# A change to a kernel

A Trainium2 kernel in Tile. Each change is traced through the code before it is run; then its result is given, and at the end why.

## The kernel

This version passes the check below. Parts that the changes do not touch are left out, as marked.

~~~python
# ... lines 1 to 3 stand in the diff
import concourse.tile as tile
from concourse import mybir
from concourse._compat import with_exitstack
from concourse.masks import make_identity
F32 = mybir.dt.float32
F32R = mybir.dt.float32r
AF = mybir.ActivationFunctionType
ALU = mybir.AluOpType
AX = mybir.AxisListType
PSUM = bass.MemoryType.PSUM
DRAM = bass.MemoryType.DRAM
P = 128
T = 512
GROUP = 8
HEADS = 8
D = 32
QUAD = 4
KG = HEADS * D // P
EPS = 1e-5
def group_norm_scales(nc, small, psum, tag, stats, gmat, eps_t):
    out = []
    for k in range(stats.shape[1]):
        mv = small.tile([P, 2], F32, name="gn_mv")
        nc.vector.bn_aggr(mv, stats[:, k, :, :].rearrange("p a s -> p (a s)"))
        ps = psum.tile([P, T], F32, name="gn_mean_ps", tag=tag)
        nc.tensor.matmul(ps[:, 0:1], lhsT=gmat, rhs=mv[:, 0:1], start=True, stop=True)
        sc = small.tile([P, 2], F32, name="gn_sc", bufs=4)
        nc.vector.tensor_copy(sc[:, 0:1], ps[:, 0:1])
        d = small.tile([P, 1], F32, name="gn_d")
        nc.vector.tensor_sub(d, mv[:, 0:1], sc[:, 0:1])
        e = small.tile([P, 1], F32, name="gn_e")
        nc.vector.scalar_tensor_tensor(e, d, d, mv[:, 1:2], ALU.mult, ALU.add)
        ps2 = psum.tile([P, T], F32, name="gn_var_ps", tag=tag)
        nc.tensor.matmul(ps2[:, 0:1], lhsT=gmat, rhs=e, start=True, stop=True)
        sd = small.tile([P, 1], F32, name="gn_sd")
        nc.scalar.activation(sd, ps2[:, 0:1], AF.Sqrt, bias=eps_t)
        nc.vector.reciprocal(sc[:, 1:2], sd)
        out.append(sc)
    return out
class Slots:
    def __init__(self):
        self.now = 0
        self.waiting = []
    def start(self, slot, gen):
        self.waiting.append([slot, gen])
    def run(self):
        for entry in list(self.waiting):
            if entry[0] <= self.now:
                try:
                    entry[0] = self.now + (next(entry[1]) or 1)
# ... lines 54 to 64 stand in the diff
    KD = DI // P
    R = w["W_dtT"].shape[0]
    NP = w["W_xpT"].shape[1]
    N = (NP - R) // 2
    HID = w["W1T"].shape[1]
# ... lines 70 to 91 stand in the diff
        return t
    def load_vec(name, src, k):
        t = wp.tile([P, k], F32, name=name)
        nc.sync.dma_start(t, src.rearrange("(k p) -> p k", p=P))
        return t
    gamma = load_vec("gamma", w["gamma"], KC)
    beta = load_vec("beta", w["beta"], KC)
    w_in = load_rows("w_in", w["W_inT"], KC)
    conv_w = wp.tile([P, KD, TAPS], F32, name="conv_w")
    nc.sync.dma_start(conv_w, w["conv_w"].rearrange("(k p) o t -> p k (o t)", p=P))
    conv_b = load_vec("conv_b", w["conv_b"], KD)
    w_xp = load_rows("w_xp", w["W_xpT"], KD)
    b_dt = load_vec("b_dt", w["b_dt"], KD)
# ... lines 105 to 111 stand in the diff
    b_1 = load_vec("b_1", w["b1"], KH)
    w_2 = load_rows("w_2", w["W2T"], KH)
    b_2 = load_vec("b_2", w["b2"], KC)
# ... lines 115 to 453 stand in the diff
        self.v = pool.tile([groups, P, L // P, P], F32, name="v_dram")
        self.x = pool.tile([groups, P, L], F32, name="x_dram")
    def image(self, b):
        return self.x[b * KG : (b + 1) * KG].rearrange("g c t -> (g c) t")
def load_stack(nc, dst, src, which):
    src = src.rearrange("s c h t -> s c (h t)")
    dst = dst.rearrange("p h t -> p (h t)").bitcast(F32)
    for i in range(2):
        if which:
            nc.sync.dma_start(dst[2 * i * D : 2 * (i + 1) * D, :], src.rearrange("s c x -> (s c) x"))
        else:
            for j in range(2):
                nc.sync.dma_start(dst[(2 * i + j) * D : (2 * i + j + 1) * D, :], src[i])
@with_exitstack
def attention_block(ctx, tc, b, stats, consts, w, out, scratch, range_t):
    nc = tc.nc
    ident, gmat, _, eps_t = consts
    C, L = out.shape
    KC = C // P
    NT = L // T
# ... lines 474 to 476 left out
    wp = ctx.enter_context(tc.tile_pool(name=f"l1w{b}", bufs=1))
    ps_s = ctx.enter_context(tc.tile_pool(name=f"l1pss{b}", bufs=2, space=PSUM))
    ps_a = ctx.enter_context(tc.tile_pool(name=f"l1psa{b}", bufs=1, space=PSUM))
    ps_2 = ctx.enter_context(tc.tile_pool(name=f"l1ps2{b}", bufs=1, space=PSUM))
    ps_o = ctx.enter_context(tc.tile_pool(name=f"l1pso{b}", bufs=1, space=PSUM))
# ... lines 482 to 486 left out
    p1 = ctx.enter_context(tc.tile_pool(name=f"l1p1{b}", bufs=1))
    p2 = ctx.enter_context(tc.tile_pool(name=f"l1p2{b}", bufs=2))
    kp = ctx.enter_context(tc.tile_pool(name=f"l1k{b}", bufs=NT + 1))
    ep = ctx.enter_context(tc.tile_pool(name=f"l1e{b}", bufs=6))
    keys = {}
# ... lines 492 to 503 left out
        with tc.tile_pool(name=f"l1p{b}", bufs=2) as pp:
# ... lines 505 to 528 left out
                halves = pp.tile([P, 2, KC, T], F32R, name="halves")
# ... lines 530 to 573 left out
    tiles = {}
# ... lines 575 to 601 left out
    def values(s):
        i, c = divmod(s, NC)
        g = i // NT
        if c == 0:
            tiles[i].po = ps_o.tile([P, T], F32, name="po")
        for h in range(4):
            nc.tensor.matmul(
                tiles[i].po[h * D : (h + 1) * D, :],
                lhsT=v[:, c, g * P + h * D : g * P + (h + 1) * D],
                rhs=todo[s].e[h // 2][:, h % 2, :],
                start=(c == 0),
                stop=(c == NC - 1),
            )
        del todo[s]
# ... lines 616 to 620 left out
            tile_.acc = ps_a.tile([P, 2, T], F32, name="acc")
# ... lines 622 to 625 left out
        acc, acc_p = tile_.acc, tile_.acc_p
# ... lines 627 to 642 left out
        acc = p1.tile([P, 3, T], F32, name="acc_sb")
        nc.vector.tensor_copy(acc[:, 0:2, :], d.acc)
        nc.vector.tensor_add(acc[:, 2, :], d.acc_2, d.acc_p[:, 0, :])
        po = p1.tile([P, T], F32, name="po_sb")
# ... lines 647 to 650 left out
        ps = ps_2.tile([P, T], F32, name="sums_ps", tag="a2")
# ... lines 652 to 657 left out
        nc.scalar.activation(res, res, AF.Identity, bias=b_qkv[:, 2 * KC + g : 2 * KC + g + 1])
        yield
        at = b * KG * NT + i
# ... lines 661 to 671 left out
    with tc.manual_schedule():
        logits(0)
        s = 0
        while s <= S or side.waiting:
# ... lines 676 to 698 left out
    ps = ctx.enter_context(tc.tile_pool(name="range_ps", bufs=1, space=PSUM))
# ... lines 700 to 714 left out
def attention_any_range(ctx, tc, consts, w, out, scratch):
    nc = tc.nc
    ident = consts[0]
    groups, _, L = scratch.x.shape
    B, C, _ = out.shape
    NT = L // T
# ... lines 721 to 723 left out
    p1 = ctx.enter_context(tc.tile_pool(name="g1", bufs=1))
    p2 = ctx.enter_context(tc.tile_pool(name="g2", bufs=2))
    ps = ctx.enter_context(tc.tile_pool(name="gps", bufs=2, space=PSUM))
# ... lines 727 to 731 left out
    with tc.For_i(0, groups, 1) as g:
# ... lines 733 to 737 left out
        bias = p1.tile([P, 1], F32, name="g_bias")
        nc.vector.tensor_copy(bias, bv.rearrange("p b g -> p (b g)")[:, bass.ds(g, 1)])
        with tc.For_i(0, NT, 1) as t:
# ... lines 741 to 745 left out
            for h in range(4):
# ... lines 747 to 764 left out
                po = ps.tile([2 * D, T], F32, name="g_po", bufs=1)
# ... lines 766 to 773 left out
                r = p2.tile([D, T], F32, name="g_r")
                nc.vector.reciprocal(r, po[D : 2 * D, :])
                nc.vector.tensor_mul(o[h * D : (h + 1) * D, :], po[0:D, :], r)
            nc.vector.scalar_tensor_tensor(o, o, bias, x, ALU.add, ALU.add)
            nc.sync.dma_start(out[bass.ds(g, 1), :, bass.ds(t * T, T)].rearrange("o c t -> (o c) t"), o)
@with_exitstack
def conv_preact_kernel(ctx: ExitStack, tc: tile.TileContext, x: bass.AP, w: dict, out: bass.AP):
    nc = tc.nc
    B, C, L = x.shape
    KC = C // P
    NT = L // T
    const = ctx.enter_context(tc.tile_pool(name="const", bufs=1))
    ident = const.tile([P, P], F32, name="ident")
    make_identity(nc, ident)
    gmat = const.tile([P, P], F32, name="gmat")
    nc.sync.dma_start(gmat, w["group_mean"])
    lnmat = const.tile([P, P], F32, name="lnmat")
    nc.vector.memset(lnmat, 1.0 / C)
    eps_t = const.tile([P, 1], F32, name="eps_t")
    nc.vector.memset(eps_t, EPS)
# ... lines 794 to 810 stand in the diff
def kernel(**inputs):
    import concourse.bacc as bacc
    import numpy as np
    from concourse.bass_utils import run_bass_kernel_spmd
    given = {n: np.asarray(a) for n, a in inputs.items()}
    B, C, H, W = given["x"].shape
    arrays = {"x": given["x"].reshape(B, C, H * W)}
    for name in ("gamma", "beta", "conv_w", "conv_b", "b_dt", "D", "b1", "b2"):
        arrays[name] = given[f"L0_conv_{name}"]
    for name in ("W_in", "W_xp", "W_dt", "W_out", "W1", "W2"):
        arrays[f"{name}T"] = given[f"L0_conv_{name}"].T
    arrays["qkv_wT"] = given["L1_conv_qkv_w"].T
    arrays["qkv_b"] = given["L1_conv_qkv_b"]
    qkv = np.arange(3 * C).reshape(3 * KG, 4, D)
    qkv[: 2 * KG] = qkv[: 2 * KG].transpose(0, 2, 1).reshape(2 * KG, 4, D)
    for name in ("qkv_wT", "qkv_b"):
        arrays[name] = arrays[name][..., qkv.reshape(-1)]
    arrays["group_mean"] = np.kron(np.eye(P // GROUP), np.ones((GROUP, GROUP))).astype(np.float32) / GROUP
    A_log = given["L0_conv_A_log"]
    R, (DI, N) = given["L0_conv_W_dt"].shape[1], A_log.shape
    arrays["A_log"] = A_log.reshape(-1, P // QUAD, QUAD, N // QUAD, QUAD).transpose(1, 4, 0, 2, 3).reshape(P, -1)
    arrays["sum4"] = np.kron(np.eye(P // QUAD), np.ones((QUAD, 1))).astype(np.float32)
    order = np.arange(P).reshape(P // QUAD, QUAD).T.reshape(-1)
# ... lines 834 to 837 left out
    pick = np.zeros((64 + R + 2 * N, N // QUAD, P // QUAD, QUAD), np.float32)
# ... lines 839 to 852 left out
~~~

## The check

Each version is built for the chip and then run in the instruction-level simulator with its race detector on. The run must end, and the outputs must be finite and agree with the reference within bounds. A version can fail by a data race, a semaphore race, a deadlock, NaN or inf, wrong values, a read of memory that it has not written, or a refusal by the build. The simulator fills memory that was never written with NaN and refuses most reads of bytes that still belong to an earlier tile. Tile gives a tile its slot at its first write; tiles of one tag take their slots in the order in which the code first writes them, while other ready work may be reordered; a deadlock over slots is found when the kernel is built. The race detector takes semaphore waits and drains, with what follows from them, as order. Queue order serves between TensorE's matmuls and transposes, except in the row-tile case below; on another engine it does not order a compute instruction's write after an earlier compute instruction's read, whatever the distance. It also counts as data races, when nothing orders them, two engines on one PSUM bank and 32-partition quadrant, reads included; two matmuls from different row tiles of one tiling mode into one bank and quadrant; and two Pool instructions in which different Q7 cores both read or both write the same 16 partitions, the cores being counted from each operand's start partition. A wait on an engine's compute instruction covers its earlier compute instructions. Most reads of SBUF or PSUM bytes last written under another tensor's name are refused, padding included.

## Change 1, to the kernel above

~~~diff
--- before.py
+++ after.py
@@ -1,3 +1,4 @@
+import heapq
 import math
 from contextlib import ExitStack
 import concourse.bass as bass
@@ -54,11 +55,148 @@
                 except StopIteration:
                     self.waiting.remove(entry)
         self.now += 1
+class Ring:
+    def __init__(self, pool, shape, name, bufs, dtype=F32, free=False):
+        self.make = lambda: pool.tile(shape, dtype, name=name, tag=name, bufs=bufs)
+        self.bufs, self.free = bufs, free
+        self.asked = 0
+        self.given = []
+class Buf:
+    def __init__(self, ring=None, parts=1, tile=None):
+        self.ring, self.parts, self.tile = ring, parts, tile
+        self.left, self.free, self.given = 0, 0.0, False
+    def __getitem__(self, part):
+        return (self, part)
+class Plan:
+    HANDOVER = 0.2
+    TABLE = 1.3
+    TABLES = {"exp": "natural_log_exp_and_others", "gelu": "gelu_and_others", "silu": "silu_and_others"}
+    class Task:
+        pass
+    def __init__(self, nc):
+        self.nc = nc
+        self.tasks = []
+        self.writer, self.readers = {}, {}
+    @staticmethod
+    def keys(items):
+        for item in items:
+            if isinstance(item, Buf):
+                for part in range(item.parts):
+                    yield item, part
+            else:
+                yield item
+    def add(self, engine, due, cost, emit, reads=(), writes=(), tables=(), lands=0.0):
+        task = Plan.Task()
+        task.engine, task.due, task.cost, task.emit = engine, due, cost, emit
+        task.tables, task.lands, task.at = tables, lands, len(self.tasks)
+        deps = set()
+        reads, writes = list(self.keys(reads)), list(self.keys(writes))
+        for key in reads:
+            deps.add(self.writer.get(key))
+        for key in writes:
+            deps.add(self.writer.get(key))
+            deps.update(self.readers.get(key, ()))
+        for key in reads:
+            self.readers.setdefault(key, []).append(task)
+        for key in writes:
+            self.writer[key], self.readers[key] = task, []
+        deps -= {None, task}
+        task.deps, task.behind = len(deps), []
+        task.ready, task.start = 0.0, None
+        for dep in deps:
+            dep.behind.append(task)
+        task.bufs = list({id(b): b for b, _ in reads + writes}.values())
+        for buf in task.bufs:
+            if buf.ring and not buf.left:
+                buf.turn = buf.ring.asked
+                buf.ring.asked += 1
+            buf.left += 1
+        self.tasks.append(task)
+    def room(self, task, now):
+        for buf in task.bufs:
+            ring = buf.ring
+            if not ring or buf.given:
+                continue
+            if not ring.free and len(ring.given) < buf.turn:
+                return False
+            if len(ring.given) >= ring.bufs:
+                old = ring.given[-ring.bufs]
+                if old.left or old.free > now:
+                    return False
+        return True
+    def order(self):
+        waiting = {}
+        for task in self.tasks:
+            waiting.setdefault(task.engine, [])
+            if not task.deps:
+                waiting[task.engine].append(task)
+        free = dict.fromkeys(waiting, 0.0)
+        times, now = [0.0], 0.0
+        table = None
+        out = []
+        dues = sorted(self.tasks, key=lambda task: task.due)
+        oldest = 0
+        while len(out) < len(self.tasks):
+            now = heapq.heappop(times)
+            while times and times[0] <= now:
+                heapq.heappop(times)
+            for engine, tasks in waiting.items():
+                if free[engine] > now:
+                    continue
+                while dues[oldest].start is not None and oldest + 1 < len(dues):
+                    oldest += 1
+                best = None
+                for task in tasks:
+                    if task.ready <= now and task.due <= dues[oldest].due + HORIZON:
+                        rank = (task.due + (SWITCH if task.tables and table not in task.tables else 0), task.at)
+                        if (best is None or rank < best[0]) and self.room(task, now):
+                            best = rank, task
+                if best is None:
+                    continue
+                task = best[1]
+                tasks.remove(task)
+                out.append(task)
+                task.table = None
+                end = now + task.cost
+                if task.tables and table not in task.tables:
+                    table = task.table = task.tables[0]
+                    end += self.TABLE
+                task.start = now
+                free[engine] = end
+                done = end + task.lands
+                heapq.heappush(times, end)
+                heapq.heappush(times, now)
+                task.new = [buf for buf in task.bufs if buf.ring and not buf.given]
+                for buf in task.new:
+                    buf.ring.given.append(buf)
+                    buf.given = True
+                for buf in task.bufs:
+                    buf.left -= 1
+                    buf.free = max(buf.free, done + self.HANDOVER)
+                    if not buf.left:
+                        heapq.heappush(times, buf.free)
+                for other in task.behind:
+                    other.deps -= 1
+                    other.ready = max(other.ready, done + (0 if other.engine == engine else self.HANDOVER))
+                    if not other.deps:
+                        waiting[other.engine].append(other)
+                        heapq.heappush(times, other.ready)
+        return out
+    def issue(self):
+        for task in self.order():
+            if task.table:
+                self.nc.scalar.preload_act_table_set(self.TABLES[task.table])
+            for buf in task.new:
+                buf.tile = buf.ring.make()
+            task.emit()
+SWITCH = 10
+HORIZON = 24
 @with_exitstack
-def mamba_block(ctx, tc, b, x, stats_in, stats_out, consts, w, out):
+def mamba_stage(ctx, tc, xs, stats_out, consts, w, outs):
     nc = tc.nc
     ident, gmat, lnmat, eps_t = consts
-    C, L = x.shape
+    IMAGES = len(xs)
+    C, L = xs[0].shape
     KC = C // P
     NT = L // T
     DI = w["conv_w"].shape[0]
@@ -70,22 +208,47 @@
     KH = HID // P
     TAPS = w["conv_w"].shape[2]
     HALO = TAPS - 1
-    PAIRS = KD // 2
     NQ = N // QUAD
+    PQ = P // QUAD
     LOW = 64
     NS = LOW + NP
-    wp = ctx.enter_context(tc.tile_pool(name=f"l0w{b}", bufs=1))
-    p1 = ctx.enter_context(tc.tile_pool(name=f"l0p1{b}", bufs=1))
-    p2 = ctx.enter_context(tc.tile_pool(name=f"l0p2{b}", bufs=2))
-    p3 = ctx.enter_context(tc.tile_pool(name=f"l0p3{b}", bufs=3))
-    rowp = ctx.enter_context(tc.tile_pool(name=f"l0r{b}", bufs=NQ))
-    drp = ctx.enter_context(tc.tile_pool(name=f"l0dr{b}", bufs=2, space=DRAM))
-    ps_y = ctx.enter_context(tc.tile_pool(name=f"l0psy{b}", bufs=1, space=PSUM))
-    ps_d = ctx.enter_context(tc.tile_pool(name=f"l0psd{b}", bufs=1, space=PSUM))
-    ps_a = ctx.enter_context(tc.tile_pool(name=f"l0psa{b}", bufs=2, space=PSUM))
-    ps_bn = ctx.enter_context(tc.tile_pool(name=f"l0psbn{b}", bufs=1, space=PSUM))
-    ps_f = ctx.enter_context(tc.tile_pool(name=f"l0psf{b}", bufs=2, space=PSUM))
-    ps_b = ctx.enter_context(tc.tile_pool(name=f"l0psb{b}", bufs=1, space=PSUM))
+    wp = ctx.enter_context(tc.tile_pool(name="l0w", bufs=1))
+    sb = ctx.enter_context(tc.tile_pool(name="l0s", bufs=2))
+    dr = ctx.enter_context(tc.tile_pool(name="l0d", bufs=2, space=DRAM))
+    ps = ctx.enter_context(tc.tile_pool(name="l0ps", bufs=2, space=PSUM))
+    def ring(name, bufs, n=1, pool=None, rows=P, dtype=F32, free=False):
+        return Ring(pool or sb, [rows, T] if n == 1 else [rows, n, T], name, bufs, dtype, free)
+    mm = ring("mm", 3, pool=ps, free=True)
+    r_yn, r_u, r_z = ring("yn", 3, KC), ring("u", KD + 1), ring("z", KD)
+    r_xm = Ring(sb, [P, HALO + T], "xm", 3)
+    r_tmp = ring("tmp", 3, free=True)
+    r_lw, r_dt = ring("lw", 2), ring("dt", 2)
+    r_dtr, r_dtur = ring("dt_rep", 4, 2), ring("dtu_rep", 4, 2)
+    r_b, r_c = ring("b", NQ), ring("c", NQ)
+    r_da0, r_da1 = ring("da0", 3), ring("da1", 2, pool=ps)
+    r_bn, r_dbu1 = ring("bn", 2, pool=ps), ring("dbu1", 3)
+    r_h, r_y = ring("h", 5, 2), ring("y", 1, pool=ps)
+    r_proj, r_bc = ring("proj", 2, rows=NS, dtype=F32R), ring("bc", 1, rows=NP)
+    r_hid, r_xb = ring("hid", 1, KH), ring("x_back", 1, KC)
+    r_gn = Ring(sb, [P, 8], "gn", 2)
+    plan = Plan(nc)
+    add = plan.add
+    def image_tile(x, t):
+        return x.rearrange("(k p) l -> p k l", p=P)[:, :, bass.ts(t, T)]
+    stats_in = [wp.tile([P, KC, NT, nc.vector.BN_STATS_DIM], F32, name=f"stats_in{b}") for b in range(IMAGES)]
+    stats_bufs = [Buf(parts=KC * NT, tile=s) for s in stats_in]
+    def first(b, t, due):
+        xt = Buf(r_h)
+        add("SP", due, 0.8, lambda: nc.sync.dma_start(xt.tile, image_tile(xs[b], t)), [], [xt], lands=3.0)
+        for k in range(KC):
+            add(
+                "DVE",
+                due,
+                0.7,
+                lambda k=k: nc.vector.bn_stats(stats_in[b][:, k, t, :], xt.tile[:, k, :]),
+                [xt],
+                [stats_bufs[b][k * NT + t]],
+            )
     def load_rows(name, src, k):
         t = wp.tile([P, k, src.shape[1]], F32, name=name)
         nc.sync.dma_start(t, src.rearrange("(k p) f -> p k f", p=P))
@@ -105,7 +268,7 @@
     d_vec = load_vec("d_vec", w["D"], KD)
     neg_a = wp.tile([P, KD, QUAD, NQ], F32, name="neg_a")
     nc.sync.dma_start(neg_a, w["A_log"].rearrange("p (k j q) -> p k j q", k=KD, j=QUAD))
-    sum4 = wp.tile([P, P // QUAD], F32, name="sum4")
+    sum4 = wp.tile([P, PQ], F32, name="sum4")
     nc.sync.dma_start(sum4, w["sum4"])
     w_out = load_rows("w_out", w["W_outT"], KD)
     w_1 = load_rows("w_1", w["W1T"], KC)
@@ -115,339 +278,328 @@
     nc.scalar.activation(neg_a, neg_a, AF.Exp)
     nc.vector.tensor_scalar_mul(neg_a, neg_a, -1.0)
     diag_d = wp.tile([P, KD, P], F32, name="diag_d")
-    perm = p1.tile([P, P], F32, name="perm", tag="bc")
+    perm = r_yn.make()[:, 0, 0:P]
     nc.sync.dma_start(perm, w["perm"])
     for k in range(KD):
         nc.vector.tensor_scalar_mul(diag_d[:, k, :], perm, d_vec[:, k : k + 1])
-    nc.vector.tensor_scalar_mul(conv_w, conv_w, 0.5)
-    nc.vector.tensor_scalar_mul(conv_b, conv_b, 0.5)
-    nc.vector.tensor_scalar_mul(w_out, w_out, 0.5)
+    taps = wp.tile([P, KD, TAPS, P], F32, name="taps")
+    for k in range(KD):
+        for j in range(TAPS):
+            nc.vector.tensor_scalar_mul(taps[:, k, j, :], ident, conv_w[:, k, j : j + 1])
     w_dt = wp.tile([NS, 2, DI], F32R, name="w_dt")
     nc.gpsimd.memset(w_dt.bitcast(F32), 0.0)
-    w_dt32 = p1.tile([R, DI], F32, name="w_dt32", tag="x_back")
+    pick = wp.tile([NS, NQ, P], F32R, name="pick")
+    w_dt32 = r_yn.make()[:R, 0, :]
     nc.sync.dma_start(w_dt32, w["W_dtT"])
     for row in (0, LOW):
         rows = slice(row, row + R)
         nc.vector.tensor_copy(w_dt[rows, 0, :], w_dt32)
         nc.vector.tensor_sub(w_dt[rows, 1, :], w_dt32, w_dt[rows, 0, :].bitcast(F32))
-    pick32 = p1.tile([NS, NQ, P], F32, name="pick32", tag="hid")
-    nc.sync.dma_start(pick32, w["pick"].rearrange("r (q p) -> r q p", p=P))
-    pick = wp.tile([NS, NQ, P], F32R, name="pick")
-    nc.vector.tensor_copy(pick, pick32)
-    state = wp.tile([P, KD, QUAD, NQ], F32, name="state")
+    pick32 = r_yn.make()[:NS, 0, :]
+    nc.sync.dma_start(pick32, w["pick"])
+    nc.vector.tensor_copy(pick.rearrange("r q p -> r (q p)"), pick32)
+    for _ in range(r_proj.bufs):
+        nc.gpsimd.memset(r_proj.make().bitcast(F32), 0.0)
+    state = wp.tile([P, IMAGES, KD, QUAD, NQ], F32, name="state")
     nc.vector.memset(state, 0.0)
-    halo = wp.tile([P, KD, HALO], F32, name="halo")
+    halo = wp.tile([P, IMAGES, KD, HALO], F32, name="halo")
     nc.vector.memset(halo, 0.0)
-    projs = []
-    for i in range(2):
-        t = wp.tile([NS, T], F32R, name=f"projs{i}")
-        nc.gpsimd.memset(t.bitcast(F32), 0.0)
-        projs.append(t)
-    gn = group_norm_scales(nc, p2, ps_f, "mm", stats_in, gmat, eps_t)
-    gn_bias = []
-    for k in range(KC):
-        t = wp.tile([P, 1], F32, name=f"gn_bias{k}")
-        nc.vector.scalar_tensor_tensor(t, gn[k][:, 0:1], -1.0, gn[k][:, 1:2], ALU.mult, ALU.mult)
-        gn_bias.append(t)
+    state_buf = Buf(parts=IMAGES * KD * QUAD * NQ, tile=state)
+    halo_buf = Buf(parts=IMAGES * KD, tile=halo)
+    scales = wp.tile([P, IMAGES, KC, 2], F32, name="scales")
+    scales_buf = Buf(parts=IMAGES * KC, tile=scales)
     def matmul(out, pairs):
         for i, (lhsT, rhs) in enumerate(pairs):
             nc.tensor.matmul(out, lhsT=lhsT, rhs=rhs, start=(i == 0), stop=(i == len(pairs) - 1))
-    def mm_tile(pool):
-        return pool.tile([P, T], F32, name="mm", tag="mm")
-    def image_tile(x, t):
-        return x.rearrange("(k p) l -> p k l", p=P)[:, :, bass.ts(t, T)]
+    def group_norm(b, k, due):
+        s = Buf(r_gn)
+        p1, p2 = Buf(mm), Buf(mm)
+        out = scales_buf[b * KC + k]
+        def aggregate():
+            nc.vector.bn_aggr(s.tile[:, 0:2], stats_in[b][:, k, :, :].rearrange("p a s -> p (a s)"))
+        def spread():
+            nc.vector.tensor_copy(s.tile[:, 2:3], p1.tile[:, 0:1])
+            nc.vector.tensor_sub(s.tile[:, 3:4], s.tile[:, 0:1], s.tile[:, 2:3])
+            nc.vector.scalar_tensor_tensor(
+                s.tile[:, 4:5], s.tile[:, 3:4], s.tile[:, 3:4], s.tile[:, 1:2], ALU.mult, ALU.add
+            )
+        def root():
+            nc.scalar.activation(s.tile[:, 5:6], p2.tile[:, 0:1], AF.Ln, bias=eps_t)
+            nc.scalar.activation(scales[:, b, k, 1:2], s.tile[:, 5:6], AF.Exp, scale=-0.5)
+        def shift():
+            nc.vector.scalar_tensor_tensor(
+                scales[:, b, k, 0:1], s.tile[:, 2:3], -1.0, scales[:, b, k, 1:2], ALU.mult, ALU.mult
+            )
+        add("DVE", due, 0.4, aggregate, [stats_bufs[b][k * NT + t] for t in range(NT)], [s])
+        add("PE", due, 0.4, lambda: matmul(p1.tile[:, 0:1], [(gmat, s.tile[:, 0:1])]), [s], [p1])
+        add("DVE", due, 0.6, spread, [p1], [s])
+        add("PE", due, 0.4, lambda: matmul(p2.tile[:, 0:1], [(gmat, s.tile[:, 4:5])]), [s], [p2])
+        add("ACT", due, 0.6, root, [p2], [s, out], ("exp",))
+        add("DVE", due, 0.2, shift, [s], [out])
     class Tile:
-        def __init__(self):
-            self.b, self.c, self.dt_rep, self.dtu_rep = [], [], {}, {}
+        pass
+    tiles = [Tile() for _ in range(IMAGES * NT)]
+    STEPS = KD * NQ * 2
+    def front(i):
+        b, t = divmod(i, NT)
+        d = tiles[i]
+        due = i * STEPS
+        yn = d.yn = Buf(r_yn, KC)
+        def norm(k):
+            y = yn.tile[:, k, :]
+            nc.scalar.activation(y, y, AF.Identity, bias=scales[:, b, k, 0:1], scale=scales[:, b, k, 1:2])
+        add("SP", due - 46, 0.8, lambda: nc.sync.dma_start(yn.tile, image_tile(xs[b], t)), [], [yn], lands=4.0)
+        for k in range(KC):
+            add("ACT", due - 41, 0.75, lambda k=k: norm(k), [yn[k], scales_buf[b * KC + k]], [yn[k]])
+        mean = Buf(mm)
+        add("PE", due - 40, 1.8, lambda: matmul(mean.tile, [(lnmat, yn.tile[:, k, :]) for k in range(KC)]), [yn], [mean])
+        sq = [Buf(r_tmp) for _ in range(KC)]
+        var = Buf(mm)
+        for k in range(KC):
+            def centre(k=k):
+                nc.vector.tensor_sub(yn.tile[:, k, :], yn.tile[:, k, :], mean.tile)
+            add("DVE", due - 39, 0.7, centre, [mean], [yn[k]])
+            square = lambda k=k: nc.scalar.activation(sq[k].tile, yn.tile[:, k, :], AF.Square)
+            add("ACT", due - 38, 0.65, square, [yn[k]], [sq[k], var] if k == 0 else [sq[k]])
+        def rstd():
+            nc.scalar.activation(var.tile, var.tile, AF.Ln, bias=eps_t)
+            nc.scalar.activation(var.tile, var.tile, AF.Exp, scale=-0.5)
+        add("PE", due - 37, 1.9, lambda: matmul(var.tile, [(lnmat, s.tile) for s in sq]), sq, [var])
+        add("ACT", due - 36, 1.25, rstd, [], [var], ("exp",))
+        for k in range(KC):
+            def scale(k=k):
+                y = yn.tile[:, k, :]
+                nc.vector.scalar_tensor_tensor(y, y, gamma[:, k : k + 1], var.tile, ALU.mult, ALU.mult)
+            def shift(k=k):
+                y = yn.tile[:, k, :]
+                nc.scalar.activation(y, y, AF.Identity, bias=beta[:, k : k + 1])
+            add("DVE", due - 35, 0.75, scale, [var], [yn[k]])
+            add("ACT", due - 34, 0.75, shift, [], [yn[k]])
+        d.u = [Buf(r_u) for _ in range(KD)]
+        for k in range(KD):
+            conv(d, b, k, due - 33 + 4 * k)
+        pp, bc = Buf(mm), Buf(r_bc)
+        proj = d.proj = Buf(r_proj)
+        d.bc = Buf(parts=1)
+        def project():
+            matmul(pp.tile[:NP, :], [(w_xp[:, k, :], d.u[k].tile) for k in range(KD)])
+        def halves():
+            nc.vector.tensor_sub(proj.tile[LOW:NS, :], pp.tile[:NP, :], proj.tile[:NP, :].bitcast(F32))
+        def store_bc():
+            d.bc.tile = dr.tile([2 * N, T], F32, name="bc_dram")
+            nc.sync.dma_start(d.bc.tile, bc.tile[R:NP, :])
+        add("PE", due - 14, 3.6, project, d.u, [pp, proj, bc])
+        add("ACT", due - 13, 0.6, lambda: nc.scalar.copy(proj.tile[:NP, :], pp.tile[:NP, :]), [pp], [proj])
+        add("ACT", due - 13, 0.6, lambda: nc.scalar.copy(bc.tile, pp.tile[:NP, :]), [pp], [bc])
+        add("SP", due - 12, 0.8, store_bc, [bc], [d.bc], lands=2.0)
+        add("DVE", due - 12, 0.7, halves, [pp, proj], [proj])
+        d.dt, d.dtu = [None] * KD, [None] * KD
+        for k in range(KD):
+            softplus(d, k, due - 12 + 3 * k + (4 if k else 0))
+    def conv(d, b, k, due):
+        px, pc, xm = Buf(mm), Buf(mm), Buf(r_xm, 2)
+        h = halo_buf[b * KD + k]
+        def project():
+            matmul(px.tile, [(w_in[:, c, bass.ts(k, P)], d.yn.tile[:, c, :]) for c in range(KC)])
+        def convolve():
+            matmul(pc.tile, [(taps[:, k, j, :], xm.tile[:, j : j + T]) for j in range(TAPS)])
+        def silu():
+            nc.scalar.activation(d.u[k].tile, pc.tile, AF.Silu, bias=conv_b[:, k : k + 1])
+        add("PE", due, 1.8, project, [d.yn], [px, xm])
+        add("POOL", due, 0.2, lambda: nc.gpsimd.tensor_copy(xm.tile[:, 0:HALO], halo[:, b, k, :]), [h], [xm[0]])
+        add("ACT", due + 1, 0.6, lambda: nc.scalar.copy(xm.tile[:, HALO:], px.tile), [px], [xm[1]])
+        add("POOL", due + 2, 0.2, lambda: nc.gpsimd.tensor_copy(halo[:, b, k, :], xm.tile[:, T:]), [xm], [h])
+        add("PE", due + 2, 3.6, convolve, [xm], [pc, d.u[k]])
+        add("ACT", due + 4, 0.6, silu, [pc], [d.u[k]], ("silu",))
+    def softplus(d, k, due):
+        pd, dt, lw, w1 = Buf(mm), Buf(r_dt), Buf(r_lw), Buf(r_tmp)
+        bias = b_dt[:, k : k + 1]
+        d.dt[k], d.dtu[k] = Buf(), Buf()
+        def exps():
+            nc.scalar.activation(dt.tile, pd.tile, AF.Relu, bias=bias)
+            nc.scalar.activation(pd.tile, pd.tile, AF.Abs, bias=bias)
+            nc.scalar.activation(pd.tile, pd.tile, AF.Exp, scale=-1.0)
+        def logs():
+            nc.scalar.activation(lw.tile, pd.tile, AF.Ln, bias=1.0)
+            nc.scalar.activation(w1.tile, pd.tile, AF.Identity, bias=1.0)
+        def rest():
+            nc.vector.scalar_tensor_tensor(w1.tile, w1.tile, -1.0, pd.tile, ALU.add, ALU.subtract)
+        def store(buf, src, name):
+            buf.tile = dr.tile([P, T], F32, name=name, bufs=2 * KD)
+            nc.sync.dma_start(buf.tile, src.tile)
+        add("PE", due, 0.8, lambda: matmul(pd.tile, [(w_dt[:, i, bass.ts(k, P)], d.proj.tile) for i in range(2)]), [d.proj], [pd, dt, lw])
+        add("ACT", due + 1, 1.95, exps, [], [pd, dt], ("exp",))
+        add("ACT", due + 1, 1.2, logs, [pd], [lw, w1], ("exp",))
+        add("DVE", due + 2, 0.7, rest, [pd], [w1])
+        add("POOL", due + 3, 1.27, lambda: nc.gpsimd.tensor_sub(lw.tile, lw.tile, w1.tile), [w1], [lw])
+        add("POOL", due + 3, 1.27, lambda: nc.gpsimd.tensor_add(dt.tile, dt.tile, lw.tile), [lw], [dt])
+        add("SP", due + 3.5, 0.8, lambda: store(d.dt[k], dt, "dt_dram"), [dt], [d.dt[k]], lands=2.0)
+        add("POOL", due + 3.5, 1.27, lambda: nc.gpsimd.tensor_mul(lw.tile, dt.tile, d.u[k].tile), [dt, d.u[k]], [lw])
+        add("SP", due + 4, 0.8, lambda: store(d.dtu[k], lw, "dtu_dram"), [lw], [d.dtu[k]], lands=2.0)
+    def gate(d, k, due):
+        pz, z = Buf(mm), Buf(r_z)
+        d.z.append(z)
+        def project():
+            matmul(pz.tile, [(w_in[:, c, bass.ds(DI + k * P, P)], d.yn.tile[:, c, :]) for c in range(KC)])
+        add("PE", due, 1.8, project, [d.yn], [pz, z])
+        add("ACT", due + 1, 0.6, lambda: nc.scalar.activation(z.tile, pz.tile, AF.Silu), [pz], [z], ("silu",))
+    def back(i):
+        b, t = divmod(i, NT)
+        d = tiles[i]
+        due = (i + 1) * STEPS + 3
+        yn = d.yn
+        for m in range(KC):
+            po = Buf(mm)
+            def project(k, po=po, m=m):
+                nc.tensor.matmul(
+                    po.tile, lhsT=w_out[:, k, bass.ts(m, P)], rhs=d.z[k].tile, start=(k == 0), stop=(k == KD - 1)
+                )
+            for k in range(0, KD, 2):
+                reads = d.z if k == 0 else d.z[k : k + 2]
+                add("PE", due + 2 * m, 1.9, lambda k=k, project=project: (project(k), project(k + 1)), reads, [po])
+            add(
+                "DVE",
+                due + 2 * m + 1,
+                0.7,
+                lambda m=m, po=po: nc.vector.tensor_add(yn.tile[:, m, :], yn.tile[:, m, :], po.tile),
+                [po],
+                [yn[m]],
+            )
+        hid = Buf(r_hid, KH)
+        xt = Buf(r_xb, KC)
+        add("SP", due + 6, 0.8, lambda: nc.sync.dma_start(xt.tile, image_tile(xs[b], t)), [], [xt], lands=4.0)
+        for f in range(KH):
+            ph = Buf(mm)
+            def up(f=f, ph=ph):
+                matmul(ph.tile, [(w_1[:, c, bass.ts(f, P)], yn.tile[:, c, :]) for c in range(KC)])
+            def gelu(f=f, ph=ph):
+                nc.scalar.activation(hid.tile[:, f, :], ph.tile, AF.Gelu, bias=b_1[:, f : f + 1])
+            add("PE", due + 5 + 1.5 * f, 1.9, up, [yn], [ph, hid] if f == 0 else [ph])
+            add("ACT", due + 6 + 1.5 * f, 0.7, gelu, [ph], [hid[f]], ("gelu",))
+        for m in range(KC):
+            acc = Buf(mm)
+            def down(f, acc=acc, m=m):
+                if f == 0:
+                    nc.tensor.matmul(acc.tile, lhsT=ident, rhs=yn.tile[:, m, :], start=True, stop=False)
+                for f in (f, f + 1):
+                    nc.tensor.matmul(
+                        acc.tile, lhsT=w_2[:, f, bass.ts(m, P)], rhs=hid.tile[:, f, :], start=False, stop=(f == KH - 1)
+                    )
+            for f in range(0, KH, 2):
+                reads = [hid, yn[m]] if f == 0 else [hid[f], hid[f + 1]]
+                add("PE", due + 19 + 4 * m + f / 2, 2.7 if f == 0 else 1.8, lambda f=f, down=down: down(f), reads, [acc])
+            def end(m=m, acc=acc):
+                x = xt.tile[:, m, :]
+                nc.vector.scalar_tensor_tensor(x, acc.tile, b_2[:, m : m + 1], x, ALU.add, ALU.add)
+                nc.vector.bn_stats(stats_out[b][:, m, t, :], x)
+            add("DVE", due + 24 + 4 * m, 1.45, end, [acc], [xt[m]])
+        add("SP", due + 29, 0.8, lambda: nc.sync.dma_start(image_tile(outs[b], t), xt.tile), [xt], [], lands=3.0)
     class Step:
-        def __init__(self):
-            self.da = [None, None]
-    tiles = [Tile() for _ in range(NT)]
-    LEAD_STEPS, LEAD = 4, 6
-    def front(t):
-        d = tiles[t]
-        yn = d.yn = p3.tile([P, KC, T], F32, name="yn")
-        nc.sync.dma_start(yn, image_tile(x, t))
-        yield 3
-        for k in range(KC):
-            nc.scalar.activation(
-                yn[:, k, :], yn[:, k, :], AF.Identity, bias=gn_bias[k], scale=gn[k][:, 1:2]
-            )
-        yield
-        mean = mm_tile(ps_f)
-        matmul(mean, [(lnmat, yn[:, k, :]) for k in range(KC)])
-        yield
-        for k in range(KC):
-            nc.vector.tensor_sub(yn[:, k, :], yn[:, k, :], mean)
-        yield
-        sq = [p3.tile([P, T], F32, name="sq", tag="th", bufs=4) for _ in range(KC)]
-        for k in range(KC):
-            nc.scalar.activation(sq[k], yn[:, k, :], AF.Square)
-        yield 3
-        var = mm_tile(ps_f)
-        matmul(var, [(lnmat, sq[k]) for k in range(KC)])
-        nc.scalar.preload_act_table_set("natural_log_exp_and_others")
-        nc.scalar.activation(var, var, AF.Ln, bias=eps_t)
-        nc.scalar.activation(var, var, AF.Exp, scale=-0.5)
-        yield
-        for k in range(KC):
-            nc.vector.scalar_tensor_tensor(
-                yn[:, k, :], yn[:, k, :], gamma[:, k : k + 1], var, ALU.mult, ALU.mult
-            )
-        yield
-        for k in range(KC):
-            nc.scalar.activation(yn[:, k, :], yn[:, k, :], AF.Identity, bias=beta[:, k : k + 1])
-        yield
-        u = d.u = [p3.tile([P, 2, T], F32, name="u") for _ in range(PAIRS)]
-        parts = Slots()
-        for k, at in enumerate((0, 2, 5, 7)):
-            parts.start(at, conv(d, k))
-        while parts.waiting:
-            parts.run()
-            yield
-        pp = mm_tile(ps_f)
-        for k in range(KD):
-            nc.tensor.matmul(
-                pp[:NP, :], lhsT=w_xp[:, k, :], rhs=u[k // 2][:, k % 2, :], start=(k == 0), stop=(k == KD - 1)
-            )
-            if k == 1:
-                yield
-        proj = d.proj = projs[t % 2]
-        nc.scalar.copy(proj[:NP, :], pp[:NP, :])
-        bc = p1.tile([NP, T], F32, name="bc")
-        nc.scalar.copy(bc, pp[:NP, :])
-        d.bc = drp.tile([2 * N, T], F32, name="bc_dram")
-        nc.sync.dma_start(d.bc, bc[R:NP, :])
-        yield
-        nc.vector.tensor_sub(proj[LOW:NS, :], pp[:NP, :], proj[:NP, :].bitcast(F32))
-        yield
-        d.dt, d.dtu = [], []
-        parts = Slots()
-        for k in range(KD):
-            parts.start(2 * k, softplus(d, k))
-        while parts.waiting:
-            parts.run()
-            yield
-    def conv(d, k):
-        px = mm_tile(ps_f)
-        matmul(px, [(w_in[:, c, bass.ts(k, P)], d.yn[:, c, :]) for c in range(KC)])
-        xm = p3.tile([P, HALO + T], F32, name="xm")
-        nc.gpsimd.tensor_copy(xm[:, 0:HALO], halo[:, k, :])
-        nc.scalar.copy(xm[:, HALO:], px)
-        nc.scalar.activation(px, px, AF.Identity, bias=conv_b[:, k : k + 1], scale=conv_w[:, k, HALO : HALO + 1])
-        yield
-        nc.gpsimd.tensor_copy(halo[:, k, :], xm[:, T:])
-        for j in range(HALO):
-            nc.vector.scalar_tensor_tensor(px, xm[:, j : j + T], conv_w[:, k, j : j + 1], px, ALU.mult, ALU.add)
-            if j == 0:
-                yield
-        yield
-        th = p3.tile([P, T], F32, name="th", tag="th", bufs=4)
-        nc.scalar.activation(th, px, AF.Tanh)
-        yield
-        nc.vector.scalar_tensor_tensor(d.u[k // 2][:, k % 2, :], th, 1.0, px, ALU.add, ALU.mult)
-    def softplus(d, k):
-        pd = mm_tile(ps_f)
-        matmul(pd, [(w_dt[:, i, bass.ts(k, P)], d.proj) for i in range(2)])
-        bias = b_dt[:, k : k + 1]
-        dt = p2.tile([P, T], F32, name="dt")
-        if k == 0:
-            nc.scalar.preload_act_table_set("natural_log_exp_and_others")
-        nc.scalar.activation(dt, pd, AF.Relu, bias=bias)
-        nc.scalar.activation(pd, pd, AF.Abs, bias=bias)
-        nc.scalar.activation(pd, pd, AF.Exp, scale=-1.0)
-        lw = p2.tile([P, T], F32, name="sp_l")
-        nc.scalar.activation(lw, pd, AF.Ln, bias=1.0)
-        w1 = p3.tile([P, T], F32, name="sp_w", tag="th", bufs=4)
-        nc.scalar.activation(w1, pd, AF.Identity, bias=1.0)
-        yield 2
-        nc.vector.scalar_tensor_tensor(w1, w1, -1.0, pd, ALU.add, ALU.subtract)
-        yield
-        nc.gpsimd.tensor_sub(lw, lw, w1)
-        nc.gpsimd.tensor_add(dt, dt, lw)
-        d.dt.append(drp.tile([P, T], F32, name="dt_dram", bufs=2 * KD))
-        nc.sync.dma_start(d.dt[k], dt)
-        dtu = p2.tile([P, T], F32, name="dtu")
-        nc.gpsimd.tensor_mul(dtu, dt, d.u[k // 2][:, k % 2, :])
-        d.dtu.append(drp.tile([P, T], F32, name="dtu_dram", bufs=2 * KD))
-        nc.sync.dma_start(d.dtu[k], dtu)
-    def gate(d, k):
-        d.z.append(p2.tile([P, T], F32, name="z", bufs=KD + 1))
-        pz = mm_tile(ps_b)
-        matmul(pz, [(w_in[:, c, bass.ds(DI + k * P, P)], d.yn[:, c, :]) for c in range(KC)])
-        th = p3.tile([P, T], F32, name="th_z", tag="th", bufs=4)
-        nc.scalar.activation(th, pz, AF.Tanh, scale=0.5)
-        yield
-        nc.vector.scalar_tensor_tensor(d.z[k], th, 1.0, pz, ALU.add, ALU.mult)
-    def back(t):
-        d = tiles[t]
-        yn, z = d.yn, d.z
-        for m in range(KC):
-            po = mm_tile(ps_b)
-            for k in range(KD):
-                nc.tensor.matmul(
-                    po,
-                    lhsT=w_out[:, k, bass.ts(m, P)],
-                    rhs=z[k],
-                    start=(k == 0),
-                    stop=(k == KD - 1),
-                )
-                if k % 2:
-                    yield
-            nc.vector.tensor_add(yn[:, m, :], yn[:, m, :], po)
-            yield
-        hid = p1.tile([P, KH, T], F32, name="hid")
-        xt = p1.tile([P, KC, T], F32, name="x_back")
-        nc.sync.dma_start(xt, image_tile(x, t))
-        for f in range(KH):
-            ph = mm_tile(ps_b)
-            matmul(ph, [(w_1[:, c, bass.ts(f, P)], yn[:, c, :]) for c in range(KC)])
-            nc.scalar.activation(hid[:, f, :], ph, AF.Gelu, bias=b_1[:, f : f + 1])
-            yield 3 if f == 1 else 1
-        nc.gpsimd.tensor_add(xt, xt, yn)
-        yield 5
-        for m in range(KC):
-            acc = mm_tile((ps_b, ps_f)[m])
-            for f in range(KH):
-                nc.tensor.matmul(
-                    acc, lhsT=w_2[:, f, bass.ts(m, P)], rhs=hid[:, f, :], start=(f == 0), stop=(f == KH - 1)
-                )
-                if f % 2:
-                    yield
-            slots.start(slots.now + 1, finish(t, xt, acc, m))
-    def finish(t, xt, acc, m):
-        nc.vector.scalar_tensor_tensor(xt[:, m, :], acc, b_2[:, m : m + 1], xt[:, m, :], ALU.add, ALU.add)
-        nc.vector.bn_stats(stats_out[:, m, t, :], xt[:, m, :])
-        if m == KC - 1:
-            nc.sync.dma_start(image_tile(out, t), xt)
-        yield
-    STEPS = KD * NQ * 2
-    LAG = 3
-    BUSY = (4, 10, 15, 21, 24, 26, 28, 30)
+        pass
     steps = {}
     def where(g):
-        t, r = divmod(g, STEPS)
+        i, r = divmod(g, STEPS)
         k, r = divmod(r, NQ * 2)
-        return t, k, r // 2, r % 2 * 2
+        return i, k, r // 2, r % 2 * 2
     def pooled(g):
-        return g % STEPS not in BUSY
-    def load_row(t, name, qd, at):
-        row = rowp.tile([P, T], F32, name=name)
-        src = tiles[t].bc[at + qd * QUAD : at + (qd + 1) * QUAD, :]
-        nc.sync.dma_start(row, src.partition_broadcast(P // QUAD))
+        return g % 4 != 3
+    def load_rep(g, name, src, ring_):
+        i, k, _, quarter = where(g)
+        rep = Buf(ring_, 2)
+        def load():
+            rows = src.tile.rearrange("(c j) t -> c (j t)", j=QUAD)[:, quarter * T : (quarter + 2) * T]
+            nc.sync.dma_start(rep.tile, rows.unsqueeze(1).to_broadcast([PQ, QUAD, 2 * T]))
+        add("SP", g - 7, 0.8, load, [src], [rep], lands=4.5)
+        return rep
+    def load_row(g, ring_, at):
+        i, _, qd, _ = where(g)
+        row = Buf(ring_)
+        def load():
+            src = tiles[i].bc.tile[at + qd * QUAD : at + (qd + 1) * QUAD, :]
+            nc.sync.dma_start(row.tile, src.partition_broadcast(PQ))
+        add("SP", g - 5, 0.8, load, [tiles[i].bc], [row], lands=4.0)
         return row
-    def load_rep(src, name, quarter, bufs):
-        rep = p2.tile([P, 2, T], F32, name=name, bufs=bufs)
-        rows = src.rearrange("(c j) t -> c (j t)", j=QUAD)[:, quarter * T : (quarter + 2) * T]
-        nc.sync.dma_start(rep, rows.unsqueeze(1).to_broadcast([P // QUAD, QUAD, 2 * T]))
-        return rep
-    def loads(s):
-        t, k, qd, quarter = where(s + 6)
-        if qd == 0 and t < NT:
-            d = tiles[t]
-            d.dtu_rep[k, quarter] = load_rep(d.dtu[k], "dtu_rep", quarter, 4)
-            d.dt_rep[k, quarter] = load_rep(d.dt[k], "dt_rep", quarter, 4)
-        for ahead, rows, at in ((6, "b", 0), (4, "c", N)):
-            t, k, qd, quarter = where(s + ahead)
-            if k == 0 and quarter == 0 and t < NT:
-                getattr(tiles[t], rows).append(load_row(t, rows, qd, at))
-    def broadcast_b(g):
-        t, k, qd, quarter = where(g)
+    def step(g):
+        i, k, qd, quarter = where(g)
+        b = i // NT
+        d = tiles[i]
+        s = steps[g] = Step()
+        if qd == 0:
+            d.dtu_rep[quarter] = load_rep(g, "dtu_rep", d.dtu[k], r_dtur)
+            d.dt_rep[quarter] = load_rep(g, "dt_rep", d.dt[k], r_dtr)
+        if k == 0 and quarter == 0:
+            d.b.append(load_row(g, r_b, 0))
+            d.c.append(load_row(g, r_c, N))
+        dt, dtu, rows_b, rows_c = d.dt_rep[quarter], d.dtu_rep[quarter], d.b[qd], d.c[qd]
+        states = [((b * KD + k) * QUAD + quarter + j) * NQ + qd for j in range(2)]
+        da = [Buf(r_da0), Buf(r_da1)]
+        bn, dbu1 = Buf(r_bn), Buf(r_dbu1)
+        h = s.h = Buf(r_h, 2)
+        def decay(j):
+            scale = neg_a[:, k, quarter + j, qd : qd + 1]
+            nc.scalar.activation(da[j].tile, dt.tile[:, j, :], AF.Exp, scale=scale)
+        def broadcast_b():
+            matmul(bn.tile, [(pick[:, qd, :], d.proj.tile)])
+        def times_b(engine, out, j, rows):
+            engine.tensor_mul(out.tile, dtu.tile[:, j, :], rows.tile)
+        def scan(j):
+            dbu = dbu1 if j else bn
+            initial = state[:, b, k, quarter + j, qd : qd + 1]
+            nc.vector.tensor_tensor_scan(h.tile[:, j, :], da[j].tile, dbu.tile, initial, ALU.mult, ALU.add)
+        def keep():
+            nc.scalar.copy(state[:, b, k, quarter : quarter + 2, qd : qd + 1], h.tile[:, :, T - 1 : T])
+        def times_c():
+            nc.gpsimd.tensor_tensor(h.tile, h.tile, rows_c.tile.unsqueeze(1).to_broadcast([P, 2, T]), ALU.mult)
+        for j in range(2):
+            add("ACT", g - 6 + j, 0.71, lambda j=j: decay(j), [dt[j]], [da[j]], ("exp",))
+        add("PE", g - 6, 0.4, broadcast_b, [d.proj], [bn])
+        if pooled(g):
+            add("POOL", g - 6, 1.27, lambda: times_b(nc.gpsimd, dbu1, 1, rows_b), [dtu[1], rows_b], [dbu1])
+        else:
+            add("DVE", g, 0.7, lambda: times_b(nc.vector, dbu1, 1, bn), [dtu[1], bn], [dbu1])
+        add("DVE", g, 0.7, lambda: times_b(nc.vector, bn, 0, bn), [dtu[0]], [bn])
+        for j, dbu in ((1, dbu1), (0, bn)):
+            add("DVE", g, 1.27, lambda j=j: scan(j), [da[j], dbu, state_buf[states[j]]], [h[j]])
+        add("ACT", g - 6, 0.25, keep, [h], [state_buf[at] for at in states])
+        add("POOL", g - 4, 2.36, times_c, [rows_c], [h])
         if quarter == 0:
-            bn = ps_bn.tile([P, T], F32, name="bn")
-            nc.tensor.matmul(bn, lhsT=pick[:, qd, :], rhs=tiles[t].proj, start=True, stop=True)
-            tiles[t].bn = bn
-    def decay(g, j):
-        t, k, qd, quarter = where(g)
-        da = (ps_a if j else p2).tile([P, T], F32, name=f"da{j}", **({} if j else {"bufs": 3}))
-        scale = neg_a[:, k, quarter + j, qd : qd + 1]
-        nc.scalar.activation(da, tiles[t].dt_rep[k, quarter][:, j, :], AF.Exp, scale=scale)
-        steps[g].da[j] = da
-    def times_b(g):
-        t, k, qd, quarter = where(g)
-        s = steps[g]
-        s.dbu1 = p3.tile([P, T], F32, name="dbu1")
-        if pooled(g):
-            nc.gpsimd.tensor_mul(s.dbu1, tiles[t].dtu_rep[k, quarter][:, 1, :], tiles[t].b[qd])
-    def scan(g):
-        t, k, qd, quarter = where(g)
-        s = steps[g]
-        d = tiles[t]
-        dtu = d.dtu_rep[k, quarter]
-        dbu0 = ps_d.tile([P, T], F32, name="dbu0")
-        if not pooled(g):
-            nc.vector.tensor_mul(s.dbu1, dtu[:, 1, :], d.bn)
-        nc.vector.tensor_mul(dbu0, dtu[:, 0, :], d.bn)
-        h = s.h = p3.tile([P, 2, T], F32, name="h", bufs=LAG + 2)
-        for j, dbu in ((1, s.dbu1), (0, dbu0)):
-            initial = state[:, k, quarter + j, qd : qd + 1]
-            nc.vector.tensor_tensor_scan(h[:, j, :], s.da[j], dbu, initial, ALU.mult, ALU.add)
-    def times_c(g):
-        t, k, qd, quarter = where(g)
-        h = steps[g].h
-        nc.gpsimd.tensor_copy(state[:, k, quarter : quarter + 2, qd : qd + 1], h[:, :, T - 1 : T])
-        nc.gpsimd.tensor_tensor(h, h, tiles[t].c[qd].unsqueeze(1).to_broadcast([P, 2, T]), ALU.mult)
-    def add_up(g):
-        t, k, qd, quarter = where(g)
-        d = tiles[t]
+            return
         if qd == 0:
-            d.y = ps_y.tile([P, T], F32, name="y")
-            nc.tensor.matmul(d.y, lhsT=diag_d[:, k, :], rhs=d.u[k // 2][:, k % 2, :], start=True, stop=False)
-        for j in range(QUAD):
-            nc.tensor.matmul(
-                d.y[j * (P // QUAD) : (j + 1) * (P // QUAD), :],
-                lhsT=sum4,
-                rhs=steps[g + j // 2].h[:, j % 2, :],
-                start=False,
-                stop=(qd == NQ - 1),
-            )
+            d.y = Buf(r_y)
+        y = d.y
+        pair = [steps.pop(g - 1), steps.pop(g)]
+        def add_up():
+            if qd == 0:
+                nc.tensor.matmul(y.tile, lhsT=diag_d[:, k, :], rhs=d.u[k].tile, start=True, stop=False)
+            for j in range(QUAD):
+                nc.tensor.matmul(
+                    y.tile[j * PQ : (j + 1) * PQ, :],
+                    lhsT=sum4,
+                    rhs=pair[j // 2].h.tile[:, j % 2, :],
+                    start=False,
+                    stop=(qd == NQ - 1),
+                )
+        add("PE", g - 3, 1.9 if qd == 0 else 1.1, add_up, [s.h for s in pair] + ([d.u[k]] if qd == 0 else []), [y])
         if qd == NQ - 1:
-            slots.start(slots.now, times_z(d, k))
-        del steps[g], steps[g + 1]
-    def times_z(d, k):
-        nc.vector.tensor_mul(d.z[k], d.y, d.z[k])
-        yield
-    slots = Slots()
+            add("DVE", g + 2.5, 0.7, lambda: nc.vector.tensor_mul(d.z[k].tile, y.tile, d.z[k].tile), [y], [d.z[k]])
+    for b in range(IMAGES):
+        for t in range(NT):
+            first(b, t, -60 + 10 * b)
+    for b in range(IMAGES):
+        for k in range(KC):
+            group_norm(b, k, -48 + 10 * b)
+    front(0)
+    for i, d in enumerate(tiles):
+        d.z, d.b, d.c, d.dt_rep, d.dtu_rep = [], [], [], {}, {}
+        if i + 1 < len(tiles):
+            front(i + 1)
+        for k in range(KD):
+            gate(d, k, i * STEPS + 8 * k - 1)
+            for g in range(NQ * 2):
+                step(i * STEPS + k * NQ * 2 + g)
+        back(i)
     with tc.manual_schedule():
-        for _ in front(0):
-            pass
-        G = NT * STEPS
-        def ahead(g):
-            loads(g)
-            if 0 <= g + 2 < G:
-                steps[g + 2] = Step()
-                decay(g + 2, 0)
-                times_b(g + 2)
-        for g in range(-6, 0):
-            ahead(g)
-            if 0 <= g + 2:
-                decay(g + 2, 1)
-        broadcast_b(0)
-        for t in range(NT):
-            d = tiles[t]
-            d.z = []
-            for k, at in enumerate((1, 11, 19, 22)):
-                slots.start(t * STEPS + at, gate(d, k))
-            slots.start((t + 1) * STEPS + 3, back(t))
-            if t + 1 < NT:
-                gen = front(t + 1)
-                if t == 0:
-                    for _ in range(LEAD_STEPS):
-                        next(gen)
-                slots.start(t * STEPS - (LEAD if t > 0 else 0), gen)
-        while slots.waiting or slots.now <= G + LAG:
-            g = slots.now
-            if g < G:
-                ahead(g)
-                scan(g)
-                times_c(g)
-            slots.run()
-            if g + 2 < G:
-                decay(g + 2, 1)
-            if g + 1 < G:
-                broadcast_b(g + 1)
-            if g % 2 and LAG <= g < G + LAG:
-                add_up(g - LAG)
+        plan.issue()
 class Scratch:
     def __init__(self, pool, groups, L):
         self.qk = pool.tile([groups, 2, L // T, 2, D, 4, T], F32, name="qk_dram")
@@ -794,17 +946,10 @@
     consts = (ident, gmat, lnmat, eps_t)
     scratch = Scratch(ctx.enter_context(tc.tile_pool(name="scratch", bufs=1, space=DRAM)), B * KG, L)
     range_t = const.tile([P, 2, B * KG * NT], F32, name="range_t")
+    stats1 = [const.tile([P, KC, NT, nc.vector.BN_STATS_DIM], F32, name=f"stats1{b}") for b in range(B)]
+    mamba_stage(tc, [x[b] for b in range(B)], stats1, consts, w, [scratch.image(b) for b in range(B)])
     for b in range(B):
-        stats0 = const.tile([P, KC, NT, nc.vector.BN_STATS_DIM], F32, name=f"stats0{b}")
-        stats1 = const.tile([P, KC, NT, nc.vector.BN_STATS_DIM], F32, name=f"stats1{b}")
-        with tc.tile_pool(name=f"first{b}", bufs=4) as pool:
-            for t in range(NT):
-                xt = pool.tile([P, KC, T], F32, name="x_first")
-                nc.sync.dma_start(xt, x[b].rearrange("(k p) l -> p k l", p=P)[:, :, bass.ts(t, T)])
-                for k in range(KC):
-                    nc.vector.bn_stats(stats0[:, k, t, :], xt[:, k, :])
-        mamba_block(tc, b, x[b], stats0, stats1, consts, w, scratch.image(b))
-        attention_block(tc, b, stats1, consts, w, out[b], scratch, range_t)
+        attention_block(tc, b, stats1[b], consts, w, out[b], scratch, range_t)
     flag = out_of_range(tc, range_t)
     with tc.If(flag > 0):
         attention_any_range(tc, consts, w, out, scratch)
~~~

### Trace

1. Hunks in order.
- `import heapq`.
- New `Ring`, `Buf`, `Plan`: a host-side list scheduler; `issue` calls `buf.ring.make()` and then `task.emit()`.
- `mamba_stage` handles all images at once.
- Pools become `wp`, `sb`, `dr`, `ps`. PSUM tags: `mm` 3, `da1` 2, `bn` 2, `y` 1. `first` loads x into ring `h`.
- `sum4` uses `PQ`, same shape.
- Setup: `perm`, `w_dt32`, `pick32` move into `yn` tiles; the three 0.5 scalings go; `taps` is new; `projs0/1` become ring `proj` with two memsets; `state` and `halo` gain an image axis; `scales` is new.
- Group norm uses Ln and Exp; the convolution moves to TensorE; Silu replaces Tanh; `bn` is multiplied in place; `keep` moves to ScalarE; the residual enters through an `ident` matmul.
- The top level calls `mamba_stage` once, then attention per image.

2. Sizes. `pick32` is `[:NS, 0, :]`, 512 columns, copied into `r (q p)`, so NQ·128 = 512, NQ = 4, N = 16. `w_dt32` has 512 columns, so DI = 512 and KD = 4. STEPS = 4·4·2 = 32, which agrees with the old `BUSY` entries up to 30. Ring `h` is `[P, 2, T]`, and KG = 2 gives C = 256, KC = 2, so `first` fits. NP = R + 32 and NS = 64 + NP ≤ 128 give R ≤ 32. R is not printed. The old memset of `projs` and the offset `LOW = 64` point to NP < 64; with R = 16, NP = 48 and NS = 112.

3. PSUM. Each tile is `[128, 512]` fp32, one bank: 3 + 2 + 2 + 1 = 8. The Trainium skill, page "PSUM — Partial Sum Buffer", gives 8 banks per partition. It fits exactly, and the pool closes before attention opens its own.

4. SBUF against the passing version, KiB per partition, `hid` taken as 16 in both (KH is not printed).
Old: yn 12, th 8, u 12, xm 6.1, dbu1 6, h 20, dt 4, sp_l 4, dtu 4, z 10, reps 32, da0 6, rows 16, bc 2, x_back 4, hid 16, projs 4 = 166.1.
New: yn 12, u 10, z 8, xm 6.1, tmp 6, lw 4, dt 4, reps 32, rows 16, da0 6, dbu1 6, h 20, proj 4, bc 2, hid 16, x_back 4, taps 8 (at 4 taps) = 164.1.
The absolute total needs L, B and HID, which are not printed. The difference is about −2 KiB, less a few hundred bytes for `state`, `halo` and `scales`.

5. Can `order` run dry and pop an empty heap? One way is that the oldest unstarted task depends on one more than `HORIZON = 24` later.
- `yn`, 3 slots: the load of tile i+1 is due 32(i−1)+18; `back(i−2)` last reads its `yn` at 32(i−1)+26. Gap 8.
- `u`, 5 slots: u[3] of tile i+1 is due 32i+13; u[2] of tile i is last read by `add_up` at 32i+14. Gap 1.
- `z`, 4 slots: gate k=0 is due 32i−1; `back(i−1)` reads z until 32i+5. Gap 6.
- `b`, `c`: the load is due 32i+2qd−5; the last readers are due 32i+2qd−13 and −11. No gap.
- Start: `first` −60, `group_norm` −48, `front(0)` −46; image 1 at −50 and −38.
- `keep` is due g−6 behind a scan due g. Gap 6.
PE tasks claim the consumer's buffer together with the bank (`[pd, dt, lw]`, `[pz, z]`, `[px, xm]`, `[pc, d.u[k]]`), so a held `mm` bank there does not wait for a slot. `room` limits each ring to `bufs` live tiles. No cycle shows in these numbers.

6. Operands. `times_b(nc.vector, bn, 0, bn)` has one PSUM input and a 4-byte PSUM output. `scan(1)` takes `da1` (PSUM) and `dbu1` (SBUF); `scan(0)` takes `da0` (SBUF) and `bn` (PSUM). The same PSUM page allows VectorE one tensor input from PSUM, and each complies. Pool tasks touch `xm`, `halo`, `lw`, `dt`, `w1`, `u`, `dtu_rep`, `dbu1`, `rows_b`, `rows_c`, `h`, all SBUF. On an unpooled step `dbu1` reads `bn` before the in-place write: the write is added later and depends on `readers`. `AF.Silu` is a listed function; on the set name `silu_and_others` the Trainium skill does not say.

7. Values. Old u = (tanh(x/2)+1)·x/2 = silu(x), now `Silu(pc + conv_b)` with unhalved taps. Old z was 2·silu with `w_out` halved; both factors are gone. Tap j multiplies `xm[:, j:j+T]` as before. `down(0)` starts with `ident`·yn (`start=True`), which replaces `tensor_add(xt, xt, yn)`. exp(−0.5·ln(var+eps)) equals the old reciprocal of the root. `state[:, b]` and `halo[:, b]` start at zero per image. The arithmetic matches.

8. First writers of new names. `s.tile` columns 0:2, 2, 3, 4, 5 are each written before they are read. `scales[..., 1:2]` comes from `root`, `[..., 0:1]` from `shift`, and `norm` depends on `shift` through `scales_buf`. `xm[:, 0:HALO]` comes from Pool and `xm[:, HALO:]` from ScalarE, both read dependencies of `convolve`. `stats_in` is complete for all NT tiles before `aggregate`. The setup tiles in `yn` are read only within the slices that their DMAs fill.

9. `proj`. Who writes every row that is read? Old code: `projs{i}` were two lasting tiles, each zeroed by `nc.gpsimd.memset(t.bitcast(F32), 0.0)` and reused as `projs[t % 2]`. New code: `nc.gpsimd.memset(r_proj.make().bitcast(F32), 0.0)` twice; the handles are dropped. For tile 0, `issue` runs `buf.tile = buf.ring.make()` at the `project` task and makes a third tile of tag `proj`, which takes a slot released by one of the zeroed tiles.
Its writes: `nc.scalar.copy(proj.tile[:NP, :], ...)`, rows 0–47, and `tensor_sub(proj.tile[LOW:NS, :], ...)`, rows 64–111.
Its reads by matmul: `matmul(pd.tile, [(w_dt[:, i, ...], d.proj.tile) ...])` in `softplus` and `(pick[:, qd, :], d.proj.tile)` in `broadcast_b`. Both take the whole tile, rows 0–111.
Rows 48–63 are never written through this tile. For tile 0 and tile 1 they hold the memset of an earlier tile; for tile 2 and up to the last they are still those bytes. Zero rows in `w_dt` would cancel them numerically, but the read itself is of bytes that belong to an earlier tile, which the simulator refuses. The gap closes only if NP = 64, and step 2 points away from that. The read occurs on every schedule, at `softplus(d, 0)` or the first `broadcast_b` of tile 0.

10. Ordering. The semaphores come from Tile's tracking of tiles, so removal of the `Slots` generators drops no hand-written wait. ScalarE and VectorE both read `pp` and `pd`; these are one tile each, whose same-bank pairs Tile serialises. `keep` reads `h` on ScalarE before Pool's `times_c` overwrites it: issued in that order, cross-engine write after read on one tile. `stats_out` is not in the plan but is read only after the stage is issued.

11. Weighing. Space, slot counts and operand rules give no build refusal in the printed lines; the Silu table name and a scheduler stall stay as smaller, unproven risks that would come earlier. The certain fault is in step 9: the first matmul over `d.proj.tile` reads rows NP to 63, last written through the discarded memset tile. The run is expected to stop there with a read of another tile's bytes.

Verdict before the run: it reads memory that it has not written, or goes out of bounds (chance of passing: 14 in 100).

### Result

The version read memory that it had not written, or went out of bounds.

~~~text
RuntimeError: Attempt to read data for sbuf tensor proj_369 (id: 74) accessed memory that's potentially conflicting with
  - proj_158 (line 60, id: 37)
~~~

## Trying a fix

Step 9 found this fault. `proj_369` (id 74) is a ring tile of the plan, and `proj_158` (id 37) is a discarded memset tile, made on line 60 in `Ring`. Rows NP to 63 need zeros under the name that the matmuls read: two lasting tiles in turn.

~~~diff
--- before.py
+++ after.py
@@ -299,6 +299,9 @@
     nc.sync.dma_start(pick32, w["pick"])
     nc.vector.tensor_copy(pick.rearrange("r q p -> r (q p)"), pick32)
-    for _ in range(r_proj.bufs):
-        nc.gpsimd.memset(r_proj.make().bitcast(F32), 0.0)
+    projs = [wp.tile([NS, T], F32R, name=f"projs{i}") for i in range(r_proj.bufs)]
+    for t in projs:
+        nc.gpsimd.memset(t.bitcast(F32), 0.0)
+    proj_turns = iter(projs * (IMAGES * NT))
+    r_proj.make = lambda: next(proj_turns)
     state = wp.tile([P, IMAGES, KD, QUAD, NQ], F32, name="state")
     nc.vector.memset(state, 0.0)
~~~

Each `proj` buffer now names a tile whose gap rows were zeroed once and are never overwritten. The plan reuses one only after its readers two tiles back have been issued, and Tile orders the new writes after those reads. Two tiles of the same size move from `sb` to `wp`, so the space total stays. The iterator holds twice the `IMAGES * NT` entries needed. A race or wrong values later in the run, hidden so far, are the remaining risk. Chance of passing: 77 in 100.

The patched version passed the check.

The patched version passed, so the refusal of the read of the gap rows is gone and no fault was hidden behind it in the simulator; it was not run on a chip. The patch cures the fault: both matmuls now read rows zeroed under their own tile. It keeps two live `proj` buffers and the plan's turns, and gives up no part of the change. The printed code shows no other ring tile with unwritten rows that are read.

## Why change 1 failed

The rule comes from the stated check: most reads of SBUF or PSUM bytes last written under another tensor's name are refused.

The same whole-tile reads stood in the passing kernel, protected by the lasting tiles `projs[t % 2]`, each zeroed under its own name.

On a chip the read is harmless if both slots received a memset, since no other line writes those rows; the printed code does not settle which slot each dropped tile took (not run).

The trace in hindsight. Step 9 decided it, by the real cause.

One count is false. Step 5 puts the last reader of `b` at "32i+2qd−13". That holds for even qd; for odd qd the step has `g % 4 == 3`, is not pooled, and the last reader is due 32i+2qd−14. Step 5 is also wrong that a held `mm` bank does not wait for a slot in the case of `[pd, dt, lw]`: `logs` also writes `w1`, a buffer of ring `tmp` that the matmul task does not claim, so `pd` can be held while `w1` waits for room. It did not stall this plan.

Steps 2 and 9 rested on the unprinted R; rows 48–63 follow from the guess R = 16. The message fits NP < 64 and gives no value. Step 9 also assumed that tile 1's slot was zeroed. Step 4 guessed `hid` and four taps; its sums recount to 166.1 and 164.1.

The first run reached the simulator, so the build accepted the space, the slots and the table names, and `order` did not stall. The patched version passed, so the arithmetic of step 7 and the orders of step 10 held within the check.

To carry over. When lasting, once-zeroed tiles become tiles made afresh from a pool tag, compare the rows each reader takes with the rows written through the new tile itself. A memset through a dropped earlier tile of the same tag does not count as a write of the new one.
